# A change to a kernel

A Trainium2 kernel in raw Bass. Each change is traced through the code before it is run; then its result is given, and at the end why.

## The inputs

From the reference program:

~~~python
kernel_name = 'mk_conv_preact_d2_conv_nhwc192_r2_d35baf'
~~~

The reference program's inputs, by name, type and shape:

~~~text
x: float32 [2, 128, 128, 96]
L0_conv_w_qkv: float32 [1, 1, 96, 288]
L0_conv_b_qkv: float32 [288]
L0_conv_w_dw: float32 [3, 3, 1, 288]
L0_conv_b_dw: float32 [288]
L0_conv_temperature: float32 [1, 4, 1, 1]
L0_conv_w_out: float32 [1, 1, 96, 96]
L0_conv_b_out: float32 [96]
~~~

## The kernel

This version passes the check below. Parts that the changes do not touch are left out, as marked.

~~~python
from contextlib import ExitStack
import concourse.bass as bass
from concourse import mybir
ALU = mybir.AluOpType
ACT = mybir.ActivationFunctionType
X = mybir.AxisListType.X
F32 = mybir.dt.float32
F16 = mybir.dt.float16
BF16 = mybir.dt.bfloat16
I32 = mybir.dt.int32
U32 = mybir.dt.uint32
P = 128
B, H, W, C = 2, 128, 128, 96
HEADS = 4
HC = C // HEADS
CV = C + 1
GN = 32
GC = C // GN
TAPS = [(dy, dx) for dy in range(3) for dx in range(3)]
WSCALE = 1024.0
PLANE = W * C
MG = 16
MC = 8
KK = 9
MR = MC * KK
HM, WM = W - 2, C - 2
ROUND = 1.5 * 2.0 ** 23
BIG = 1.0e30
TWO_ONES = 0x3C003C00
PADW = W + 2
XCR = C + 6
QROWS = 32
NQ = H // QROWS
def by_planes(d):
    return d.rearrange("y (x c) -> x y c", c=C)
class Count:
    def __init__(self, eng, sem):
        self.eng, self.sem, self.n = eng, sem, 0
    def done(self, ins):
        self.n += 1
        ins.then_inc(self.sem, 1)
        return self.n
    def then_wait(self, ins):
        self.eng.wait_ge(self.sem, self.done(ins))
def chunk_stats(nc, img, row, stats, q, groups):
    for g in groups:
        last = nc.vector.bn_stats(stats[:, g, bass.ds(q, 1), :].rearrange("p a s -> p (a s)"),
                                  img[:, bass.ds(row, QROWS), GC * g:GC * g + GC])
    return last
# ... lines 50 to 62 left out
def group_stats(nc, dve, c, stats, dev, part, ps, mom, ready, summed, rooted):
    group_stats_local(nc, c, stats, part, dev)
    c.then_wait(nc.vector.tensor_copy(part[:, 3, :], part[:, 0, :]))
    dve.sem_inc(ready, 1)
    dve.wait_ge(summed, 1)
    c.then_wait(nc.vector.tensor_copy(mom[:, 0, :], ps[:, 0, :]))
    c.then_wait(nc.vector.tensor_tensor(part[:, 0, :], part[:, 0, :], mom[:, 0, :], ALU.subtract))
    c.then_wait(nc.vector.tensor_tensor(part[:, 0, :], part[:, 0, :], part[:, 0, :], ALU.mult))
    c.then_wait(nc.vector.tensor_tensor(part[:, 1, :], part[:, 1, :], part[:, 0, :], ALU.add))
    dve.sem_inc(ready, 1)
    dve.wait_ge(rooted, 1)
    c.then_wait(nc.vector.reciprocal(mom[:, 1, :], mom[:, 1, :]))
def group_stats_sums(nc, pe, k, part, ps, ready, summed):
    for step, line in ((0, 3), (1, 1)):
        pe.wait_ge(ready, step + 1)
        nc.tensor.matmul(ps[:, step, :], k["mean_ones"][:, :], part[:, line, :], start=True,
                         stop=True).then_inc(summed, 1)
def group_stats_root(nc, act, k, ps, mom, summed, rooted):
    act.wait_ge(summed, 2)
    nc.scalar.activation(mom[:, 1, :], ps[:, 1, :], ACT.Sqrt, bias=k["eps"][:, 0:1]).then_inc(rooted, 1)
STACKS = 13
def stack_weights(eng, hi, lo, wa, wb, wc, sem):
    def move(dst, src):
        eng.dma_start(dst, src).then_inc(sem, 16)
    by_dx = lambda t, lines, dx: t[lines].rearrange("p (a b) o -> p a b o", b=3)[:, :, dx, :]
    move(wa[0:C], hi[0:C])
    move(wa[C:P], hi[0:32])
    move(wb[0:C], lo[0:C])
    move(wb[C:P], hi[32:64])
    for dx in range(3):
        move(wc[32 * dx:32 * dx + 32], by_dx(hi, slice(64, C), dx))
        move(wc[C + dx:C + dx + 1], by_dx(hi, slice(C, CV), dx))
        move(wc[C + 3 + dx:C + 4 + dx], by_dx(lo, slice(C, CV), dx))
def load_image(eng, x_image, img, loaded, chunks=range(NQ)):
    for q in chunks:
        rows = slice(QROWS * q, QROWS * q + QROWS)
        eng.dma_start(img[:, rows, :], x_image.rearrange("y x c -> x y c")[:, rows, :]).then_inc(loaded[q], 16)
def prepare(nc, k, ins, x, img, img_in):
    with ExitStack() as ctx:
        sb = lambda n, s, d: ctx.enter_context(nc.sbuf_tensor(n, s, d))
        sem = lambda n: ctx.enter_context(nc.semaphore(n))
# ... lines 104 to 111 left out
        ps_wv = ctx.enter_context(nc.psum_tensor("ps_wv", [C, 2, 512], F32))
# ... lines 113 to 190 left out
        def _(act):
            act.wait_ge(made, 1)
            nc.scalar.activation(wqk_hi[:], w_full[:, :, 0:2 * C], ACT.Copy, scale=WSCALE).then_inc(rounded, 1)
        @block.tensor
        def _(pe):
            pe.wait_ge(pooled, 1)
            pe.wait_ge(made, 1)
            for t in range(KK):
                last = nc.tensor.transpose(ps_wv[:, t // 5, (t % 5) * CV:(t % 5) * CV + CV],
                                           w_full[:, t, 2 * C:3 * C], k["ident"][0:CV, 0:CV])
            last.then_inc(turned, 1)
ATT_SEMS = ("stat_ready", "stat_summed", "stat_rooted", "a_dve", "padded", "ones_made", "ones_in", "turned",
# ... lines 203 to 205 left out
def attention(nc, b, k, x, img, x1_dram, x1_out, sems):
    UNITS = H // 4
    PAIRS = H // 2
    MOVES = 6
    with ExitStack() as ctx:
        sb = lambda n, s, d: ctx.enter_context(nc.sbuf_tensor(f"{n}{b}", s, d))
        psum = lambda n, s: ctx.enter_context(nc.psum_tensor(f"{n}{b}", s, F32))
# ... lines 213 to 249 left out
            def load_rows(u, s, first=False):
                if b > 0:
                    if not first:
                        sp.wait_ge(turned, u - 1)
                    sp.dma_start(img[:, bass.ds(u * 4, 4), :], xcol[:, bass.ds(u * 4, 4), :]
                                 ).then_inc(rows_ready[s], 16)
            def spread(u, s):
                sp.wait_ge(lo_done, u + 1)
                rows = bass.ds(u * (4 * PADW) + PADW, 4 * PADW)
                lo = lambda c, d: low[32 * c:32 * c + 32, s].rearrange("p y x -> p (y x)")[:, d:4 * PADW]
                sp.dma_start(flat(xb[0:C])[:, rows], flat(xa[0:C])[:, rows]).then_inc(parts_in[s], 16)
                sp.dma_start(flat(xa[C:P])[:, rows], lo(0, 0)).then_inc(parts_in[s], 16)
                sp.dma_start(flat(xb[C:P])[:, rows], lo(1, 0)).then_inc(parts_in[s], 16)
                for dx in range(3):
                    sp.dma_start(flat(xc[32 * dx:32 * dx + 32])[:, bass.ds(u * (4 * PADW) + PADW, 4 * PADW - dx)],
                                 lo(2, dx)).then_inc(parts_in[s], 16)
# ... lines 266 to 301 left out
        def _(dve):
# ... lines 303 to 315 left out
            def norm(u, s, first=False):
                dve.wait_ge(turned, u + 1)
                if not first:
                    dve.wait_ge(hi_done, u - 1)
                    dve.wait_ge(lo_done, u - 1)
                nc.vector.tensor_scalar(z[:, s, :], ps_w[0:C, s, :], mom_t[:, 0:1], mom_t[:, 1:2], ALU.subtract,
                                        ALU.mult).then_inc(normed, 1)
            def low_part(u, s, first=False):
                dve.wait_ge(hi_done, u + 1)
                if not first:
                    dve.wait_ge(parts_in[s], (u - s) * (8 * MOVES))
                nc.vector.tensor_tensor(low[:, s, :, 1:W + 1], z[:, s, :].rearrange("p (y x) -> p y x", x=W),
                                        xa[0:C, bass.ds(u * 4 + 1, 4), 1:W + 1], ALU.subtract
                                        ).then_inc(lo_done, 1)
            def qk_low(u, s):
                dve.wait_ge(qk_hi, u + 1)
                nc.vector.tensor_tensor(qk[:, s, :, 2 * C:4 * C],
                                        ps[s][:, 0:4 * C].rearrange("p (r o) -> p r o", r=2),
                                        qk[:, s, :, 0:2 * C], ALU.subtract).then_inc(qk_lo, 1)
# ... lines 335 to 378 left out
            def add_rows(u, s):
                dve.wait_ge(outs, u + 1)
                rows = img[:, bass.ds(u * 4, 4), :]
                nc.vector.scalar_tensor_tensor(rows, ps[s][:, 0:4 * C].rearrange("p (y c) -> p y c", c=C),
                                               1.0 / WSCALE, rows, ALU.mult, ALU.add).then_inc(evac, 1)
            PER = QROWS // 4
# ... lines 385 to 397 left out
            def high(u, s):
                act.wait_ge(normed, u + 1)
                nc.scalar.activation(xa[0:C, bass.ds(u * 4 + 1, 4), 1:W + 1],
                                     z[:, s, :].rearrange("p (y x) -> p y x", x=W), ACT.Copy).then_inc(hi_done, 1)
            def qk_high(u, s, first=False):
                act.wait_ge(conv_done, u + 1)
                if not first:
                    act.wait_ge(gram_done, u - 1)
                nc.scalar.activation(qk[:, s, :, 0:2 * C], ps[s][:, 0:4 * C].rearrange("p (r o) -> p r o", r=2),
                                     ACT.Copy).then_inc(qk_hi, 1)
# ... lines 408 to 444 left out
            def turn(u, s, first=False):
                if b > 0:
                    pe.wait_ge(rows_ready[s], (u - s) * 8 + 16)
                elif u % (QROWS // 4) == 0:
                    pe.wait_ge(img_in[u // (QROWS // 4)], 16)
                if not first:
                    pe.wait_ge(normed, u - 1)
                for r in range(4):
                    last = nc.tensor.transpose(ps_w[0:C, s, r * W:r * W + W], img[:, 4 * u + r, :], k["ident"][:, :])
                last.then_inc(turned, 1)
            def conv(bank, y, rows, wa, wb, wc, n, sem_):
                for r in range(rows):
                    out = bank[:, r * n:r * n + n]
                    for t, (dy, dx) in enumerate(TAPS):
                        row = y + r + dy
                        nc.tensor.matmul(out, xa[:, row, dx:dx + W], wa[:, t, :], start=(t == 0), stop=False)
                        nc.tensor.matmul(out, xb[:, row, dx:dx + W], wb[:, t, :], start=False, stop=False)
                    for dy in range(3):
                        last = nc.tensor.matmul(out, xc[:, y + r + dy, 0:W], wc[:, dy, :],
                                                start=False, stop=(dy == 2))
                last.then_inc(sem_, 1)
            def conv_qk(u, s, first=False):
                if not first:
                    pe.wait_ge(qk_lo, u - 1)
                conv(ps[s], u * 2, 2, k["wa"], k["wb"], k["wc"], 2 * C, conv_done)
            def grams(u, s):
                pe.wait_ge(qk_lo, u + 1)
                for r in range(2):
                    q = lambda j: qk[:, s, r, j * C:j * C + C]
                    mm = lambda out, a, c_: nc.tensor.matmul(out, a, c_, start=False, stop=False,
                                                             skip_group_check=True)
                    mm(ps_g[0][0:C, 0:4 * C], q(1), qk[:, s, r, :])
                    mm(ps_g[1][0:C, 0:C], q(3), q(0))
                    last = mm(ps_g[1][0:C, C:3 * C], q(0),
                              qk[:, s, r, :].rearrange("p (a o) -> p a o", a=2)[:, :, 0:C])
                last.then_inc(gram_done, 1)
            def rows_spread(u, s):
                pe.wait_ge(parts_in[s], (u - s) * (8 * MOVES) + 16 * MOVES)
# ... lines 483 to 528 left out
            def conv_out(u, s, first=False):
                if not first:
                    pe.wait_ge(evac, u - 1)
                conv(ps[s], u * 4, 4, wfa, wfb, wfc, C, outs)
# ... lines 533 to 537 left out
def motif_grams(nc, b, k, img, f_dram, x1_out, pick_dram, att_sems):
    with ExitStack() as ctx:
        sb = lambda n, s, d: ctx.enter_context(nc.sbuf_tensor(f"{n}{b}", s, d))
        psum = lambda n, s: ctx.enter_context(nc.psum_tensor(f"{n}{b}", s, F32))
        sem = lambda n: ctx.enter_context(nc.semaphore(f"{n}{b}"))
# ... lines 543 to 569 left out
        PER = 6
        Q = 4
# ... lines 572 to 578 left out
            def load(g, s, first=False):
                if not first:
                    sp.wait_ge(lo_done, g - 1)
                for ki in range(3):
                    sp.dma_start(stage[s][0:HM, ki], f[ki:ki + HM, bass.ds(g * MC, MC), :]
                                 ).then_inc(stage_in[s], 16)
# ... lines 585 to 597 left out
            sp.wait_ge(x1_out, 16 * Q)
            sp.wait_ge(f_out, 16 * Q)
        @block.gpsimd
        def _(pool):
            for q in range(1, Q):
                r = slice(32 * q, 32 * q + 32)
                pool.wait_ge(sub_done, q + 1)
                if q == 1:
                    pool.wait_ge(f_done, 1)
                fg = f[:, r, :].rearrange("p y (g j) -> p y g j", j=GC)
                nc.gpsimd.tensor_tensor(fg, fg, mom[:, 1, :].unsqueeze(1).unsqueeze(3)
                                        .to_broadcast([P, 32, GN, GC]), ALU.mult).then_inc(f_done, 1)
        @block.scalar
        def _(act):
            group_stats_root(nc, act, k, ps_s, mom, summed, rooted)
            def high(i, s, first):
                act.wait_ge(stage_in[s], i * 48 + 48)
                if not first:
                    act.wait_ge(main_done, i * 2 + (s - 1))
                nc.scalar.activation(by_shift(patches[s], 0), stage[s][0:HM], ACT.Copy).then_inc(hi_done, 1)
            def halve(i, s, first):
                act.wait_ge(main_done, i * 2 + (s + 1))
                if not first:
                    act.wait_ge(a_done, i * 2 + (s - 1))
                nc.scalar.activation(half[:, s, :], ps_a[s][0:MR, 0:MR], ACT.Copy, scale=0.5).then_inc(half_done, 1)
            def store(q):
                act.wait_ge(f_done, q + 1)
                r = slice(32 * q, 32 * q + 32)
                act.dma_start(by_planes(f_dram)[:, r, :], f[:, r, :]).then_inc(f_out, 16)
            high(0, 0, True)
            high(0, 1, True)
            store(0)
            for s in range(2):
                halve(0, s, True)
                high(1, s, False)
                store(s + 1)
            store(3)
            with act.Fori(1, MG // 2 - 1) as i:
                for s in range(2):
                    halve(i, s, False)
                    high(i + 1, s, False)
            for s in range(2):
                halve(MG // 2 - 1, s, False)
            for step, dst in enumerate((g_turn, g_all)):
                for j in range(3):
                    n = min(PER, MG - PER * j)
                    act.wait_ge(post_pe, 3 * step + j + 1)
                    nc.scalar.activation(dst[:, PER * j:PER * j + n, :],
                                         ps_t[j][0:MR, 0:n * MR].rearrange("p (g r) -> p g r", r=MR),
                                         ACT.Copy).then_inc(post_act, 1)
        @block.tensor
        def _(pe):
            group_stats_sums(nc, pe, k, part, ps_s, ready, summed)
            def grams(i, s, first):
                pe.wait_ge(lo_done, i * 2 + (s + 1))
                if not first:
                    pe.wait_ge(a_done, i * 2 + (s - 1))
                for w in range(WM):
                    cols = slice(3 * MC * w, 3 * MC * w + MR)
                    last = nc.tensor.matmul(ps_a[s][0:MR, 0:2 * MR], patches[s][0:HM, 0, cols],
                                            patches[s][0:HM, :, cols], start=(w == 0), stop=(w == WM - 1))
                last.then_inc(main_done, 1)
            grams(0, 0, True)
            grams(0, 1, True)
            with pe.Fori(1, MG // 2) as i:
                grams(i, 0, False)
                grams(i, 1, False)
            pe.wait_ge(a_done, MG)
            for g in range(MG):
                last = nc.tensor.matmul(ps_t[g // PER][0:MR, (g % PER) * MR:(g % PER) * MR + MR], g_half[:, g, :],
                                        k["order"][:, :], start=True, stop=True)
                if g % PER == PER - 1 or g == MG - 1:
                    last.then_inc(post_pe, 1)
            for g in range(MG):
                if g % PER == 0:
                    pe.wait_ge(post_act, g // PER + 1)
                out = ps_t[g // PER][0:MR, (g % PER) * MR:(g % PER) * MR + MR]
                nc.tensor.matmul(out, g_turn[:, g, :], k["order"][:, :], start=True, stop=False)
                last = nc.tensor.matmul(out, k["order"][:, :], g_turn[:, g, :], start=False, stop=True)
                if g % PER == PER - 1 or g == MG - 1:
                    last.then_inc(post_pe, 1)
            pe.wait_ge(pick_pe, 1)
            nc.tensor.matmul(ps_a[0][0:MR, 0:MG * MC], k["same_block"][:, :],
                             tmp[:].rearrange("p g d -> p (g d)"), start=True, stop=True).then_inc(post_pe, 1)
            pe.wait_ge(pick_pe, 2)
            nc.tensor.transpose(ps_a[1][0:MG, 0:MR], mn[:, :], k["ident"][0:MR, 0:MR]).then_inc(post_pe, 1)
        @block.vector
        def _(dve):
            c = Count(dve, own)
            group_stats(nc, dve, c, k["stats"], k["dev"], part, ps_s, mom, ready, summed, rooted)
            moment = lambda m: mom[:, m, :].unsqueeze(1).unsqueeze(3).to_broadcast([P, 32, GN, GC])
            for q in range(Q):
                r = slice(32 * q, 32 * q + 32)
                fg = f[:, r, :].rearrange("p y (g j) -> p y g j", j=GC)
                nc.vector.tensor_tensor(fg, img[:, r, :].rearrange("p y (g j) -> p y g j", j=GC), moment(0),
                                        ALU.subtract).then_inc(sub_done, 1)
                if q == 0:
                    dve.wait_ge(sub_done, 1)
                    nc.vector.tensor_tensor(fg, fg, moment(1), ALU.mult).then_inc(f_done, 1)
            def low(i, s):
                dve.wait_ge(hi_done, i * 2 + (s + 1))
                nc.vector.tensor_tensor(by_shift(patches[s], 1), stage[s][0:HM], by_shift(patches[s], 0),
                                        ALU.subtract).then_inc(lo_done, 1)
            def half_gram(i, s):
                dve.wait_ge(half_done, i * 2 + (s + 1))
                nc.vector.tensor_tensor(g_half[:, bass.ds(i * 2 + s, 1), :],
                                        ps_a[s][0:MR, MR:2 * MR].unsqueeze(1), half[:, s, :].unsqueeze(1),
                                        ALU.add).then_inc(a_done, 1)
            low(0, 0)
            low(0, 1)
            with dve.Fori(0, MG // 2 - 1) as i:
                for s in range(2):
                    half_gram(i, s)
                    low(i + 1, s)
            for s in range(2):
                half_gram(MG // 2 - 1, s)
            dve.wait_ge(post_act, 6)
            c.then_wait(nc.vector.tensor_tensor(g_all[:], g_all[:], k["same_block"][:, :].unsqueeze(1)
                                                .to_broadcast([MR, MG, MR]), ALU.mult))
            c.then_wait(nc.vector.tensor_reduce(blk[:], g_all[:].rearrange("p g (j d) -> p g d j", d=MC), X,
                                                ALU.add))
            own8 = k["own"][:, :].unsqueeze(1).to_broadcast([MR, MG, MC])
            iota8 = k["iota"][0:MR, 0:MC].unsqueeze(1).to_broadcast([MR, MG, MC])
            c.then_wait(nc.vector.tensor_tensor(tmp[:], blk[:], own8, ALU.mult))
            c.then_wait(nc.vector.tensor_reduce(sqc[:, :], tmp[:], X, ALU.add))
            dve.sem_inc(pick_pe, 1)
            dve.wait_ge(post_pe, 7)
            c.then_wait(nc.vector.tensor_tensor(d2[:], ps_a[0][0:MR, 0:MG * MC].rearrange("p (g d) -> p g d", d=MC),
                                                sqc[:, :].unsqueeze(2).to_broadcast([MR, MG, MC]), ALU.add))
            c.then_wait(nc.vector.scalar_tensor_tensor(d2[:], blk[:], -2.0, d2[:], ALU.mult, ALU.add))
            c.then_wait(nc.vector.tensor_scalar(tmp[:], own8, BIG, None, ALU.mult))
            c.then_wait(nc.vector.tensor_tensor(d2[:], d2[:], tmp[:], ALU.add))
            c.then_wait(nc.vector.tensor_reduce(mn[:, :], d2[:], X, ALU.min))
            c.then_wait(nc.vector.tensor_tensor(d2[:], d2[:], mn[:, :].unsqueeze(2).to_broadcast([MR, MG, MC]),
                                                ALU.is_equal))
            c.then_wait(nc.vector.tensor_scalar(tmp[:], iota8, -float(MC), None, ALU.add))
            c.then_wait(nc.vector.tensor_tensor(tmp[:], tmp[:], d2[:], ALU.mult))
            c.then_wait(nc.vector.tensor_reduce(mn[:, :], tmp[:], X, ALU.min))
            c.then_wait(nc.vector.tensor_scalar(mn[:, :], mn[:, :], float(MC), None, ALU.add))
            dve.sem_inc(pick_pe, 1)
            dve.wait_ge(post_pe, 8)
            c.then_wait(nc.vector.tensor_copy(nnt[:, :], ps_a[1][0:MG, 0:MR]))
            u, ge, cu, ku, kui, t1, t2, cm = (sel[:, j, :] for j in range(8))
            jj = k["iota"][0:MG, 0:KK]
            c.then_wait(nc.vector.tensor_reduce(u, nnt[:, :].rearrange("p (j d) -> p j d", d=MC), X, ALU.max))
            c.then_wait(nc.vector.tensor_tensor(eq2[:, :].rearrange("p (j d) -> p j d", d=MC),
                                                nnt[:, :].rearrange("p (j d) -> p j d", d=MC),
                                                u.unsqueeze(2).to_broadcast([MG, KK, MC]), ALU.is_equal))
            c.then_wait(nc.vector.tensor_reduce(cm, eq2[:, :].rearrange("p (j d) -> p j d", d=MC), X, ALU.add))
            c.then_wait(nc.vector.tensor_tensor(t1, u, jj, ALU.subtract))
            c.then_wait(nc.vector.tensor_scalar(ge, t1, 0.0, None, ALU.is_ge))
            c.then_wait(nc.vector.tensor_scalar(t1, t1, float(KK), None, ALU.add))
            c.then_wait(nc.vector.scalar_tensor_tensor(ku, ge, -float(KK), t1, ALU.mult, ALU.add))
            c.then_wait(nc.vector.scalar_tensor_tensor(cu, ge, -1.0, jj, ALU.add, ALU.add))
            c.then_wait(nc.vector.tensor_scalar(t1, ku, 3.0, None, ALU.is_ge))
            c.then_wait(nc.vector.tensor_scalar(t2, ku, 6.0, None, ALU.is_ge))
            c.then_wait(nc.vector.tensor_tensor(kui, t1, t2, ALU.add))
            c.then_wait(nc.vector.scalar_tensor_tensor(t1, kui, float(C - 3), ku, ALU.mult, ALU.add))
            c.then_wait(nc.vector.scalar_tensor_tensor(t2, cu, float(PLANE), t1, ALU.mult, ALU.add))
            c.then_wait(nc.vector.tensor_scalar(offs[:, :], t2, k["group_base"][0:MG, :], None,
                                                ALU.add))
            dve.sem_inc(picks, 1)
            c.then_wait(nc.vector.tensor_scalar(cm, cm, 1.0 / MC, None, ALU.mult))
            dve.sem_inc(picks, 1)
def motif_terms(nc, b, k, x, f_dram, x1_dram, pick_dram, out):
    R = 16
    N = H // R
    SLOTS = 4
    NR = R + 2
    BR = 4
    PRODS, RNDS = 4, 3
    with ExitStack() as ctx:
        sb = lambda n, s, d: ctx.enter_context(nc.sbuf_tensor(f"{n}{b}", s, d))
        sem = lambda n: ctx.enter_context(nc.semaphore(f"{n}{b}"))
        near = sb("near", [P, SLOTS, NR * C], F32)
        near2 = sb("near2", [P, SLOTS, NR * C], F32)
        fc = sb("fc", [P, SLOTS, R * C], F32)
        x1c = sb("x1c", [P, SLOTS, R * C], F32)
        prod = sb("prod", [P, PRODS, R, WM], F32)
        rnd_m = sb("rnd_m", [P, 2, R, WM], F32)
        rnd = sb("rnd", [P, RNDS, R, WM], F32)
        over = sb("over", [P, 2, R, WM], BF16)
        if b + 1 < B:
            x_next = sb("x_next", [P, 2 * QROWS, C], F32)
            next_in = [sem(f"next_in{j}_") for j in range(2)]
            next_stats = sem("next_stats")
        pick = sb("pick", [P, 4], F32)
        scale = sb("scale", [P, KK], F32)
        index_f = sb("index_f", [P, 2, N], F32)
        index = sb("index", [P, 2, N], I32)
        acc = [ctx.enter_context(nc.psum_tensor(f"acc{s}_{b}", [P, R // BR, 512], F32)) for s in range(2)]
        (pick_in, own, scaled, indexed, edged, prod_v, prod_p, rm_done, rnd_done, over_done, acc_done, out_ready,
         fold) = (
            sem(n) for n in ("pick_in", "t_dve", "scaled", "indexed", "edged", "prod_v", "prod_p", "rm_done",
                             "rnd_done", "over_done", "acc_done", "out_ready", "fold"))
        stored, near_in, near2_in, fc_in, x1_in = ([sem(f"{n}{j}_") for j in range(SLOTS)]
                                                   for n in ("stored", "near_in", "near2_in", "fc_in", "x1_in"))
        moved = [sem(f"moved{s}_") for s in range(2)]
        steps = [(2 * m + s, sh) for m in range(N // 2) for sh in range(KK) for s in range(2)]
        number = {st: n for n, st in enumerate(steps)}
        on_pool = [sh in (1, 4, 7) for i, sh in steps]
        STATS_PER, STATS_AT, LOAD_AT = 13, 19, 6
        after = {i: number[(i, KK - 1)] + 1 for i in range(N)}
        first_row = lambda i: max(R * i - 2, 0)
        last_row = lambda i: min(R * i + R - 1, HM - 1)
        def product_made(eng, n):
            eng.wait_ge(prod_p if on_pool[n] else prod_v, sum(p == on_pool[n] for p in on_pool[:n + 1]))
        def product_inputs(eng, n):
            i, sh = steps[n]
            s = i % SLOTS
            if sh == 0:
                eng.wait_ge(near_in[s], 16 * (i // SLOTS + 1))
                eng.wait_ge(fc_in[s], 16 * (i // SLOTS + 1))
                eng.wait_ge(edged, 2 if i == N - 1 else 1)
            else:
                eng.wait_ge(moved[i % 2], 16 * (8 * (i // 2) + sh))
            if n >= PRODS:
                eng.wait_ge(over_done, n - PRODS + 1)
        def product(vec, n):
            i, sh = steps[n]
            s, (dy, dx) = i % SLOTS, TAPS[sh]
            fv = fc[:, s, :].rearrange("p (r c) -> p r c", c=C)[:, :, dx:dx + WM]
            nv = near[:, s, :].rearrange("p (r c) -> p r c", c=C)[:, 2 - dy:2 - dy + R, 0:WM]
            return vec.tensor_tensor(prod[:, n % PRODS], fv, nv, ALU.mult)
        def run(i):
            a = (first_row(i) - (R * i - 2)) * C
            return slice(a, a + (last_row(i) - first_row(i)) * C + WM)
        out_p = out[b].rearrange("y x c -> y (x c)")
        block = ctx.enter_context(nc.Block())
        @block.sync
        def _(sp):
            def load_rows(dst, src, i, sem_):
                sp.dma_start(dst[:, i % SLOTS, :], src[:, R * i * C:(R * i + R) * C]).then_inc(sem_[i % SLOTS], 16)
            for j in range(2):
                for half_ in range(2):
                    sp.dma_start(pick[:, 2 * j + half_:2 * j + half_ + 1],
                                 pick_dram[b, j, half_].rearrange("g (c o) -> (g c) o", o=1)
                                 ).then_inc(pick_in, 16)
            def load_next(q, piece):
                rows, slot = QROWS // 4, QROWS * (q % 2)
                if q >= 2 and piece == 0:
                    sp.wait_ge(next_stats, q - 1)
                sp.dma_start(x_next[:, slot + rows * piece:slot + rows * (piece + 1), :],
                             x[b + 1].rearrange("y x c -> x y c")[:, QROWS * q + rows * piece:
                                                                  QROWS * q + rows * (piece + 1), :]
                             ).then_inc(next_in[q % 2], 16)
            def store(i):
                sp.wait_ge(out_ready, i + 1)
                sp.dma_start(out_p[:, R * i * C:(R * i + R) * C], x1c[:, i % SLOTS, :]
                             ).then_inc(stored[i % SLOTS], 16)
            for i in range(2):
                load_rows(fc, f_dram, i, fc_in)
            for n, (i, sh) in enumerate(steps):
                if sh >= 1:
                    if sh == 1:
                        sp.wait_ge(near2_in[i % SLOTS], 16 * (i // SLOTS + 1))
                    product_made(sp, n - 2)
                    sp.dma_start(near[MC - sh:P:MC, i % SLOTS, run(i)], near2[MC - sh:P:MC, i % SLOTS, run(i)]
                                 ).then_inc(moved[i % 2], 16)
                if sh == 3 and i + 2 < N:
                    if i >= 2:
                        product_made(sp, number[(i - 2, KK - 1)])
                        product_made(sp, number[(i - 2, KK - 2)])
                        if b == 1:
                            sp.wait_ge(fold, i - 1)
                    load_rows(fc, f_dram, i + 2, fc_in)
                if i >= 2 and sh == 1:
                    store(i - 2)
                if sh == 1 and i < 2:
                    load_rows(x1c, x1_dram, i, x1_in)
                q, part = (n - LOAD_AT) // STATS_PER, (n - LOAD_AT) % STATS_PER
                if b + 1 < B and 0 <= q < NQ and part in (0, 3, 6, 9):
                    load_next(q, part // 3)
                if sh == 5 and i + 2 < N:
                    if i >= 2:
                        sp.wait_ge(stored[(i + 2) % SLOTS], 16 * ((i + 2) // SLOTS))
                    load_rows(x1c, x1_dram, i + 2, x1_in)
            for i in range(N - 2, N):
                store(i)
            for j in range(SLOTS):
                sp.wait_ge(stored[j], 16 * (N // SLOTS))
        @block.gpsimd
        def _(pool):
            def gather(i, second):
                s = i % SLOTS
                pool.indirect_dma_start(
                    (near2 if second else near)[:, s, run(i)], None, f_dram.rearrange("y (e o) -> (y e) o", o=1),
                    bass.IndirectOffsetOnAxis(ap=index[:, second, i:i + 1], axis=0)
                ).then_inc((near2_in if second else near_in)[s], 16)
            nc.gpsimd.memset(near[:, 0, 0:2 * C], 0.0).then_inc(edged, 1)
            pool.wait_ge(indexed, 1)
            for second in range(2):
                gather(0, second)
                gather(1, second)
            for n, (i, sh) in enumerate(steps):
                if sh in (2, 4) and i + 2 < N:
                    if sh == 2 and i >= 2:
                        product_made(pool, number[(i - 2, KK - 1)])
                        product_made(pool, number[(i - 2, KK - 2)])
                    if sh == 2 and i + 2 == N - 1:
                        nc.gpsimd.memset(near[:, (i + 2) % SLOTS, R * C:NR * C], 0.0).then_inc(edged, 1)
                    gather(i + 2, sh // 2 - 1)
                if on_pool[n]:
                    product_inputs(pool, n)
                    product(nc.gpsimd, n).then_inc(prod_p, 1)
        @block.vector
        def _(dve):
            c = Count(dve, own)
            dve.wait_ge(pick_in, 64)
            for i in range(N):
                last = nc.vector.tensor_scalar(index_f[:, :, i], pick[:, 0:2], float(first_row(i) * C), None,
                                               ALU.add)
            c.then_wait(last)
            nc.vector.tensor_copy(index[:], index_f[:]).then_inc(indexed, 1)
            nc.vector.tensor_scalar(scale[:, :], k["second_block"][:, :], pick[:, 3:4], None, ALU.mult)
            c.then_wait(nc.vector.tensor_scalar(k["first_part"][:, :], k["second_block"][:, :], -1.0, 1.0, ALU.mult,
                                                ALU.add))
            nc.vector.scalar_tensor_tensor(scale[:, :], k["first_part"][:, :], pick[:, 2:3], scale[:, :],
                                           ALU.mult, ALU.add).then_inc(scaled, 1)
            dve.wait_ge(scaled, 1)
            def overshoot(n):
                sh = steps[n][1]
                dve.wait_ge(rnd_done, n + 1)
                if n >= 2:
                    dve.wait_ge(acc_done, n - 1)
                nc.vector.scalar_tensor_tensor(over[:, n % 2], prod[:, n % PRODS], scale[:, sh:sh + 1],
                                               rnd[:, n % RNDS], ALU.mult, ALU.is_lt).then_inc(over_done, 1)
            def finish(i):
                dve.wait_ge(acc_done, after[i])
                dve.wait_ge(x1_in[i % SLOTS], 16 * (i // SLOTS + 1))
                if b == 1:
                    dve.wait_ge(fold, i + 1)
                v = x1c[:, i % SLOTS, :].rearrange("p (m c) -> p m c", c=BR * C)
                nc.vector.tensor_tensor(v, v, acc[i % 2][:, :, 0:BR * C], ALU.add).then_inc(out_ready, 1)
            def own_patches(i):
                s = i % SLOTS
                dve.wait_ge(fc_in[s], 16 * (i // SLOTS + 1))
                dve.wait_ge(x1_in[s], 16 * (i // SLOTS + 1))
                fv = fc[:, s, :].rearrange("p (r c) -> p r c", c=C)
                xv = x1c[:, s, :].rearrange("p (r c) -> p r c", c=C)
                top, end = (2 if i == 0 else 0), (R - 2 if i == N - 1 else R)
                rows = [(slice(top, end), 3.0)]
                rows += [(slice(r, r + 1), r + 1.0) for r in range(top)]
                rows += [(slice(r, r + 1), float(R - r)) for r in range(end, R)]
                for r, in_rows in rows:
                    for cols, in_cols in ((slice(2, C - 2), 3.0), (slice(0, C, C - 1), 1.0),
                                          (slice(1, C - 1, C - 3), 2.0)):
                        last = nc.vector.scalar_tensor_tensor(xv[:, r, cols], fv[:, r, cols], in_rows * in_cols,
                                                              xv[:, r, cols], ALU.mult, ALU.add)
                last.then_inc(fold, 1)
            def stats_share(n):
                q, part = (n - STATS_AT) // STATS_PER, (n - STATS_AT) % STATS_PER
                if 0 <= q < NQ:
                    if part == 0:
                        dve.wait_ge(next_in[q % 2], 64 * (q // 2 + 1))
                    groups = range(GN * part // STATS_PER, GN * (part + 1) // STATS_PER)
                    last = chunk_stats(nc, x_next, QROWS * (q % 2), k["stats"], q, groups)
                    if part == STATS_PER - 1:
                        last.then_inc(next_stats, 1)
            LAG = 2
            for n in range(len(steps) + LAG):
                if n < len(steps) and not on_pool[n]:
                    product_inputs(dve, n)
                    product(nc.vector, n).then_inc(prod_v, 1)
                if n >= LAG:
                    overshoot(n - LAG)
                    i, sh = steps[n - LAG]
                    if i >= 2 and sh == 0:
                        finish(i - 2)
                    if b == 1 and sh == 3:
                        own_patches(i)
                if b + 1 < B and n < len(steps):
                    stats_share(n)
            finish(N - 2)
            finish(N - 1)
            if b + 1 < B:
                dve.wait_ge(next_stats, NQ)
        @block.scalar
        def _(act):
            act.wait_ge(scaled, 1)
            for n, (i, sh) in enumerate(steps):
                product_made(act, n)
                if n >= 2:
                    act.wait_ge(rnd_done, n - 1)
                nc.scalar.activation(rnd_m[:, n % 2], prod[:, n % PRODS], ACT.Identity,
                                     bias=k["plus_round"][:, 0:1], scale=scale[:, sh:sh + 1]).then_inc(rm_done, 1)
                act.wait_ge(rm_done, n + 1)
                if n >= RNDS:
                    act.wait_ge(acc_done, n - RNDS + 1)
                nc.scalar.activation(rnd[:, n % RNDS], rnd_m[:, n % 2], ACT.Identity,
                                     bias=k["minus_round"][:, 0:1]).then_inc(rnd_done, 1)
        @block.tensor
        def _(pe):
            for n, (i, sh) in enumerate(steps):
                dx = TAPS[sh][1]
                bank = acc[i % 2]
                if sh == 0:
                    if i >= 2:
                        pe.wait_ge(out_ready, i - 1)
                    for m in range(R // BR):
                        nc.tensor.matmul(bank[:, m, 0:BR * C], k["zeros"][:, 0:P], k["zeros"][:, 0:BR * C],
# ... lines 999 to 1009 left out
def build(nc, x, w_qkv, b_qkv, w_dw, b_dw, temperature, w_out, b_out, out):
    f_dram = [nc.dram_tensor(f"f_planes{b}", (H, PLANE), F32).ap() for b in range(B)]
    x1_dram = [nc.dram_tensor(f"x1_planes{b}", (H, PLANE), F32).ap() for b in range(B)]
    pick_dram = nc.dram_tensor("picks_dram", (B, 2, 2, MG, MC), F32).ap()
    ins = dict(w_qkv=w_qkv, b_qkv=b_qkv, w_dw=w_dw, b_dw=b_dw, temperature=temperature, w_out=w_out, b_out=b_out)
    with ExitStack() as ctx:
        sb = lambda n, s, d: ctx.enter_context(nc.sbuf_tensor(n, s, d))
# ... lines 1017 to 1030 left out
        x1_out = [ctx.enter_context(nc.semaphore(f"x1_out{b}")) for b in range(B)]
        att_sems = {n: ctx.enter_context(nc.semaphore(n)) for n in ATT_SEMS}
        for b in range(B):
            with nc.sbuf_tensor(f"img{b}", [P, H, C], F32) as img:
# ... lines 1035 to 1039 left out
_INS = ["x", "L0_conv_w_qkv", "L0_conv_b_qkv", "L0_conv_w_dw", "L0_conv_b_dw", "L0_conv_temperature",
        "L0_conv_w_out", "L0_conv_b_out"]
def kernel(**inputs):
# ... lines 1043 to 1048 left out
    for name in _INS:
        a = np.ascontiguousarray(inputs[name])
        arrays[f"in_{name}"] = a
        args.append(nc.dram_tensor(f"in_{name}", a.shape, my.dt.from_np(a.dtype), kind="ExternalInput").ap())
    out = nc.dram_tensor("out_0", (B, H, W, C), F32, kind="ExternalOutput").ap()
# ... lines 1054 to 1057 left out
~~~

## The check

Each version is built for the chip and then run in the instruction-level simulator with its race detector on. The run must end, and the outputs must be finite and agree with the reference within bounds. A version can fail by a data race, a semaphore race, a deadlock, NaN or inf, wrong values, a read of memory that it has not written, or a refusal by the build. The simulator fills memory that was never written with NaN and refuses most reads of bytes that still belong to an earlier tile. The race detector takes semaphore waits and drains, with what follows from them, as order. Queue order serves between TensorE's matmuls and transposes, except in the row-tile case below; on another engine it does not order a compute instruction's write after an earlier compute instruction's read, whatever the distance. It also counts as data races, when nothing orders them, two engines on one PSUM bank and 32-partition quadrant, reads included; two matmuls from different row tiles of one tiling mode into one bank and quadrant; and two Pool instructions in which different Q7 cores both read or both write the same 16 partitions, the cores being counted from each operand's start partition. A wait on an engine's compute instruction covers its earlier compute instructions. Most reads of SBUF or PSUM bytes last written under another tensor's name are refused, padding included.

## Change 1, to the kernel above

~~~diff
--- before.py
+++ after.py
@@ -795,7 +795,7 @@
         moved = [sem(f"moved{s}_") for s in range(2)]
         steps = [(2 * m + s, sh) for m in range(N // 2) for sh in range(KK) for s in range(2)]
         number = {st: n for n, st in enumerate(steps)}
-        on_pool = [sh in (1, 4, 7) for i, sh in steps]
+        on_pool = [sh in (1, 3, 6, 8) for i, sh in steps]
         STATS_PER, STATS_AT, LOAD_AT = 13, 19, 6
         after = {i: number[(i, KK - 1)] + 1 for i in range(N)}
         first_row = lambda i: max(R * i - 2, 0)
~~~

### Trace

1. The single hunk alters `on_pool`, from `sh in (1, 4, 7)` to `sh in (1, 3, 6, 8)`. It decides which engine makes each product, and so touches `prod_p`, `prod_v`, the waits of `product_made`, and which engine waits on `moved`, `near_in`, `fc_in` and `over_done`. Buffers read or written are `near`, `fc` and `prod`. No shape changes. N = 8, 144 steps, with number 18m + 2sh + s.

2. Counts. `product_made` waits for the number of flags equal to `on_pool[n]` up to n. For n = 0, 1 (sh 0, vector) this is `prod_v` 1, 2. For n = 2, 3 (sh 1, pool) it is `prod_p` 1, 2, and n = 16, 17 (sh 8, pool) give `prod_p` 7, 8. Each engine increments its own semaphore in n order and the list is rebuilt from the flags, so the counts remain consistent to n = 143.

3. Operand legality: sh 3, 6 and 8 on GpSimd are fp32 SBUF `tensor_tensor` multiplies of the same form as sh 1, with no PSUM operand. Every operand starts at partition 0, so each Q7 core keeps its own partitions.

4. Reuse of `prod`: product n waits `over_done` >= n - 3, so overshoot n - 4 has read slot n % 4. That overshoot waited for `rnd_done`, behind the ScalarE read of the slot. This holds on either engine.

5. Reuse of `near`, `near2` and `fc`: does waiting on only sh 8 and sh 7 of i - 2 still cover both engines? Sh 8 is now pool and sh 7 vector, one of each, and those are each engine's last product of that tile. The gather at sh 2 and the `fc` load at sh 3 are covered. Pool itself waited for the sh 8 move before its product, which also protects `near2` for the gather at sh 4. The memset at i + 2 == N - 1 sits behind the same waits.

6. Moves inside one tile: SP's move (i, sh) waits `product_made(sp, n - 2)`, which is product (i, sh - 1). That product waited `moved[i % 2]` at 16 * (8 * (i // 2) + sh - 1). Each move therefore follows its predecessor's completion, whichever engine multiplies. The chain also covers earlier reads of `near` by the other engine.

7. Between tiles: `moved[0]` serves i = 0, 2, 4, 6. Is the move for (2, 1), n = 20, ordered after completion of the move for (0, 8), n = 16? Product (0, 8) waits `moved[0]` >= 128. The seven earlier moves give 112, and the (0, 8) move supplies the last 16. SP issues the (2, 1) move after `near2_in[2]` and product 18 = (2, 0), a vector product.

8. What product 18 implies: before the change VectorE made product 16 itself, so it had passed `moved[0]` >= 128 before product 18. Now pool carries that wait. VectorE before product 18 has issued overshoots only up to n = 15, because iteration 17 ends with `overshoot(15)`; that needs products up to 15. `product_inputs(dve, 18)` waits `near_in[2]`, `fc_in[2]`, `edged` and `over_done` >= 15, that is overshoot 14. None depends on product 16 or its move.

9. Other SP waits between: at n = 17 SP waits product 15, (1, 7), on vector. Steps 18 and 19 have sh 0 and issue no move. At n = 20 `near2_in[2]` comes from a gather issued at pool step (0, 4). `store(0)`, whose `out_ready` would imply product 16, is called after the move. The `load_next` calls wait at most on `next_stats`, from VectorE work that does not wait for product 16 either. Nothing closes it.

10. Consequence: the moves of n = 16 and n = 20 can be in flight together on `moved[0]`, and increments of the later one can satisfy pool's wait for 128 before the earlier has landed. The Trainium skill's DMA page says completion is not FIFO per issuing engine and warns about two DMAs in flight on one semaphore. The moves write slots 0 and 2, so they do not overlap each other.

11. The odd half: the move for (3, 1), n = 21, comes after `store(0)`. Its `finish(0)` follows overshoot 18 on VectorE, hence overshoot 17 and product 17, which waited for the move of (1, 8). That side closes; the even side repeats at n = 38 and 56.

12. Deadlock: pool's product 16 needs move 16, which needs product 14 on vector and earlier work only; no cycle appears. Omitted lines do not alter the printed SP and VectorE sequences. Forecast: an ambiguous wait on `moved[0]`, reported as a semaphore race. The possible stale `near` read is a consequence of that same early release.

Verdict before the run: it fails with a semaphore race (chance of passing: 12 in 100).

### Result

The version failed with a semaphore race.

~~~text
SemaphoreRace: SP (I-8437) increments semaphore 199:moved0_0 from 128 to 144 and is not ordered after Pool (I-8635)'s wait for it >= 128, which can be met by SP (I-8431) (incremented it to 128) and also by this update: on hardware the wait may pass after either.
~~~

## Trying a fix

Steps 7 to 10 found it: I-8431 is the (0, 8) move to 128, I-8437 the (2, 1) move to 144, I-8635 Pool's wait before product 16. SP must wait for that product before issuing I-8437; one guard covers every tile.

~~~diff
--- before.py
+++ after.py
@@ -852,4 +852,6 @@
                     if sh == 1:
                         sp.wait_ge(near2_in[i % SLOTS], 16 * (i // SLOTS + 1))
+                        if i >= 2:
+                            product_made(sp, number[(i - 2, KK - 1)])
                     product_made(sp, n - 2)
                     sp.dma_start(near[MC - sh:P:MC, i % SLOTS, run(i)], near2[MC - sh:P:MC, i % SLOTS, run(i)]
~~~

Product (i - 2, 8) follows Pool's wait on `moved[i % 2]`, so the first move of tile i now follows that wait, at n = 20, 38 and 56 too. The new wait needs no later SP work: product 16 needs move 16 and overshoot 12, so no cycle forms. The `prod_p` count comes from the same flag list. The remaining risk is a second fault that the first report hid; the slot reuse of `near`, `fc` and `prod` looks covered. Chance of passing: 90 in 100.

The patched version passed the check.

The run confirms that the guard closes the race and that the check finds no second fault; the patched version was not run on a chip. It cures the fault and keeps the new split, but gives up overlap of the next even tile's first move with product (i - 2, 8). "SP must wait for that product" is too strong: SP could wait there for `moved[i % 2]` to reach `16 * 8 * (i // 2)`, which orders the move after the increments that Pool's wait counted (not run).

## Why change 1 failed

For a wait for at least a count, a further increment is safe when it is ordered after the wait, or after the increments that the wait counted; the message reports the lack of such order. Before the change VectorE made both the sh 8 and the sh 0 products, so its own order placed the wait before the product that releases the next move. The Trainium skill's DMA page gives the ground: a later DMA's engine increments can fill an earlier one's count. On a chip Pool could thus read stale `near` rows (not run).

The trace in hindsight. The forecast of the trace was right, by the real cause; steps 7 to 10 decided it.

Two counts are false: step 1 gives 144 steps and step 2 ends at n = 143, but `steps` has 4 * 9 * 2 = 72 entries, so n ends at 71. Step 6 is also too wide: for sh = 1 the product before the move has sh = 0, and `product_inputs` gives it no wait on `moved`, which is the gap that steps 7 and 8 examine. Step 9 gives a false ground for `load_next`: the first increment of `next_stats` comes in VectorE's iteration 31, after `overshoot(16)` has waited, through `rnd_done`, for product 16. What holds is that no `load_next` call before n = 32 waits on `next_stats`, so none of them orders the move at n = 20. None of this changes the verdict.

The odd side closing at `store(0)` in step 11, and the repeats at n = 38 and 56, follow from the code; the message names only the first pair. On the odd side the guard therefore repeats an order that the code already had. Step 12 notes left-out lines but the race does not rest on them.

To carry over. When work is redistributed between engines, check, for each semaphore and each wait for at least a count, that any increment which the wait did not count is ordered after that wait, or after the increments that it counted; per-engine counts that stay consistent do not show this.
